# A change to a kernel

A Trainium2 kernel in raw Bass. Each change is traced through the code before it is run; then its result is given, and at the end why.

## The inputs

The reference program's inputs, by name, type and shape:

~~~text
x: float32 [4096, 256]
adj: float32 [4096, 4096]
L0_gnn_W: float32 [4, 64, 64]
L0_gnn_V: float32 [4, 2, 64, 1]
L0_gnn_enc_bn_gamma: float32 [256]
L0_gnn_enc_bn_beta: float32 [256]
L0_gnn_enc_mlp_W: float32 [256, 256]
L0_gnn_enc_mlp_b: float32 [256]
L0_gnn_enc_mlp_bn_gamma: float32 [256]
L0_gnn_enc_mlp_bn_beta: float32 [256]
L0_gnn_dec_mlp_W: float32 [256, 256]
L0_gnn_dec_mlp_b: float32 [256]
L0_gnn_dec_mlp_bn_gamma: float32 [256]
L0_gnn_dec_mlp_bn_beta: float32 [256]
~~~

## The kernel

This version passes the check below. Parts that the changes do not touch are left out, as marked.

~~~python
from contextlib import ExitStack
import concourse.bass as bass
from concourse import mybir
ALU = mybir.AluOpType
ACT = mybir.ActivationFunctionType
F32 = mybir.dt.float32
F16 = mybir.dt.float16
F8 = mybir.dt.float8e4
ds = bass.ds
P = 128
N = 4096
F = 256
H = 4
D = F // H
NT = N // P
NB = F // P
HP = 2
CH = 2048
NCH = N // CH
BK = 512
# ... lines 21 to 35 stand in the diff
def build(nc, xT, x, adjT, W, WT, V, enc_g, enc_b, encm_WT, encm_bias, encm_g, encm_b,
# ... lines 37 to 43 stand in the diff
        def sb(name, shape, dt=F32):
            return ctx.enter_context(nc.sbuf_tensor(name, shape, dt))
        def sem(name):
            return ctx.enter_context(nc.semaphore(name))
        vals = sb("vals", [P, NT, F])
        agg = sb("agg", [P, NB, N])
        ering = sb("ering", [P, RING, HP * CH])
# ... lines 51 to 56 stand in the diff
        vbd = sb("vbd", [P, NB, 2 * H])
        wenc = sb("wenc", [P, NB, F])
        wdec = sb("wdec", [P, NB, F])
        cols = sb("cols", [P, NB, 8])
        f2h = sb("f2h", [P, NT, H])
        dsm = sb("dsm", [P, 32])
        rsm = sb("rsm", [P, 32])
        ident = sb("ident", [P, P])
        ones16 = sb("ones16", [P, 2], F16)
        eps = sb("eps", [P, 2])
        stats = sb("stats", [P, NB, NC, 6])
        mv = sb("mv", [P, NB, 2])
        bnc = sb("bnc", [P, 3, NB, 4])
# ... lines 70 to 76 stand in the diff
        stage = io[:, 2048:6144].rearrange("p (s n) -> p s n", s=2)
        rden = io[:, 6144:8192]
        adjg_w = io[:, :].rearrange("p (s t n) -> p s t n", s=2, t=NT)
# ... lines 80 to 86 stand in the diff
        tmp_dec = f1b[:, :, :, :].rearrange("p a h (k n) -> p a (h k) n", n=BK)
        yc = ering[:, 0:2, :]
        xn = ering[:, 2:4, :].rearrange("p a (t f) -> p (a t) f", f=F)
        x1s = ering[:, 0:2, :].bitcast(F16).rearrange("p a (t c) -> p (a t) c", c=2 * F)
        dtmp = f1b[:, 0, :, :].rearrange("p h (k f) -> p (h k) f", f=F)
        utmp = f1b[:, 1, :, :].rearrange("p h (k f) -> p (h k) f", f=F)
        ybuf = agg[:, 0, :].rearrange("p (k f) -> p k f", f=F)
        s = {k: sem(k) for k in (
            "zeroed", "w_in", "mlp_in", "cols_in", "ident_set", "ones_set",
# ... lines 96 to 108 stand in the diff
        stage_in = [sem(f"stage_in{k}") for k in range(2)]
        adj_stored = [sem(f"adj_stored{k}") for k in range(RING)]
        adjg_in = [sem(f"adjg_in{k}") for k in range(2)]
        out_free = [sem(f"out_free{k}") for k in range(GT)]
        def first_visit(p):
            return p in (0, NB)
        def visit(p):
            return sum(first_visit(q) for q in range(p))
        def reload(p):
            return p - visit(p)
        def chunk(p):
            return (p % PASSES) // NB
# ... lines 121 to 147 stand in the diff
        @block.sync
        def _(sp):
            sp.wait_ge(s["zeroed"], 3)
            with nc.allow_non_contiguous_dma(reason="single columns of the small V"):
                for h in range(H):
                    rows, b, c = slice(D * (h % 2), D * (h % 2) + D), h // 2, D * (h % 2)
                    sp.dma_start(wtbd[rows, b, c:c + D], WT[h]).then_inc(s["w_in"], 16)
                    sp.dma_start(vbd[rows, b, h:h + 1], V[h, 0]).then_inc(s["w_in"], 16)
                    sp.dma_start(vbd[rows, b, H + h:H + h + 1], V[h, 1]).then_inc(s["w_in"], 16)
                    sp.dma_start(wm[rows, b, c:c + D], W[h]).then_inc(s["w_in"], 16)
# ... lines 158 to 164 left out
            def store_f1(c):
                sp.wait_ge(s["f1_copied"], (c + 1) * NC // NCH)
                sp.dma_start(f1_d[:, c * CH:(c + 1) * CH], f1row[:, c * CH:(c + 1) * CH])\
                    .then_inc(s["f1_stored"], 16)
                sp.wait_ge(s["f1_stored"], 16 * (c + 1))
            def load_f1(p):
                for h in range(HP):
                    src = f1_d[pair(p) * HP + h:pair(p) * HP + h + 1, chunk(p) * CH:(chunk(p) + 1) * CH]
                    sp.dma_start(f1b[:, p % 2, h, :], src.to_broadcast([P, CH])).then_inc(f1_in[p % 2], 16)
# ... lines 174 to 223 stand in the diff
                    sp.dma_start(den_d[pair(p) * HP + h:pair(p) * HP + h + 1, chunk(p) * CH:(chunk(p) + 1) * CH],
                                 rden[D * h:D * h + 1, :]).then_inc(s["den_stored"], 16)
                sp.wait_ge(s["den_stored"], 32 * (p + 1))
                for h in range(HP):
                    src = den_d[pair(p) * HP + h, chunk(p) * CH:(chunk(p) + 1) * CH]
                    sp.dma_start(dsm[D * h:D * h + D, :], src.rearrange("(q c) -> q c", c=32))\
# ... lines 230 to 238 left out
            def load_rec(p):
                for h in range(HP):
                    src = rec_d[pair(p) * HP + h:pair(p) * HP + h + 1, chunk(p) * CH:(chunk(p) + 1) * CH]
                    sp.dma_start(rden[D * h:D * h + D, :], src.to_broadcast([D, CH])).then_inc(s["rden_in"], 16)
            for p in range(2 * PASSES):
# ... lines 244 to 270 stand in the diff
            sp.wait_ge(s["e_used"], halves(2 * PASSES * NT))
            sp.dma_start(xn, x.rearrange("(t p) f -> p t f", p=P)).then_inc(s["xn_in"], 16)
            sp.wait_ge(s["agg_done"], 2 * PASSES)
            adj_v = adj8.rearrange("(t p) n -> p t n", p=P)
            def load_group(g, slot):
                sp.dma_start(adjg_w[:, slot, :, :], adj_v[:, :, ds(g * (GI // 4), GI // 4)]).then_inc(adjg_in[slot], 16)
            def store_group(g):
                for k in range(GT):
                    sp.wait_ge(s["y_ready"], GT * g + k + 1)
                    sp.dma_start(out[ds(g * GI + k * P, P), :], ybuf[:, k, :]).then_inc(out_free[k], 16)
            load_group(0, 0)
            load_group(1, 1)
            with sp.Fori(0, NG // 2 - 1) as gg:
                for v in range(2):
                    sp.wait_ge(s["u_full"], GT * (2 * gg + v + 1))
# ... lines 286 to 292 left out
        def _(pool):
# ... lines 294 to 299 left out
                               base=0, pattern=[[-1, P]], channel_multiplier=1).then_inc(s["ident_set"], 1)
            pool.memset(vx[:, :, :, :], 1.0).then_inc(s["ones_set"], 1)
            pool.memset(ones16[:, :], 1.0).then_inc(s["ones_set"], 1)
            pool.memset(eps[:, 0:1], EPS_BN).then_inc(s["ones_set"], 1)
# ... lines 304 to 321 stand in the diff
                        held(pool)
                        for h in range(HP):
                            pool.tensor_tensor(vd[:, h * D:(h + 1) * D], v[:, h * D:(h + 1) * D], his[h],
# ... lines 325 to 335 stand in the diff
                if p == PASSES:
                    pool.wait_ge(s["e_used"], halves(NT * PASSES))
                    pool.memset(vx[:, :, :, :], 0.0).then_inc(s["vx_zero"], 1)
                    pool.wait_ge(s["vx_zero"], 1)
                    pool.wait_ge(s["tr_copied"], NT // 2)
                steps(p, 0)
                with pool.Fori(1, ITS) as it:
                    steps(p, it)
# ... lines 344 to 379 stand in the diff
                act.activation(tmp[:, 0, slot + v, :], ps[:, bank + v, :], ACT.Exp, bias=b)
                act.activation(tmp[:, 1, slot + v, :], ps[:, bank + v, :], ACT.Relu, bias=b).then_inc(s[free], 1)
            def bn_sqrt(k):
                act.wait_ge(s["bn_mv"], k + 1)
                act.activation(bnc[:, k, :, 0], mv[:, :, 1], ACT.Sqrt, bias=eps[:, 0:1]).then_inc(s["bn_sd"], 1)
            def encoder():
# ... lines 386 to 394 left out
                with act.Fori(0, 2) as i:
                    for v in range(NC):
                        act.wait_ge(s["tr_full"], NC * i + v + 1)
# ... lines 398 to 426 left out
            def hi(g):
# ... lines 428 to 430 left out
            def lo(g):
                act.wait_ge(s["d_made"], g + 1)
                act.activation(x1s[:, 8 * g:8 * g + 8, F:2 * F], dtmp[:, 8 * (g % 2):8 * (g % 2) + 8, :],
                               ACT.Copy, scale=SCALE).then_inc(s["lo_made"], 1)
# ... lines 435 to 445 stand in the diff
            bn_sqrt(2)
            act.wait_ge(s["bn_step"], 4 * 3)
            for c in range(4):
                affine_out(c)
# ... lines 450 to 465 left out
            with act.Fori(0, NG) as g:
                for k in range(GT):
                    act.wait_ge(s["u_full"], GT * g + k + 1)
                    act.activation(utmp[:, k, :], ps[:, k, F:2 * F], ACT.Copy, scale=1.0 / SCALE)\
                        .then_inc(s["lo_scaled"], 1)
                    act.activation(degs[:, k, 0:1], ps[:, 4 + k, 0:1], ACT.Sqrt).then_inc(s["deg_sqrt"], 1)
                    act.wait_ge(s["y_step"], 3 * (GT * g + k) + 3)
# ... lines 473 to 475 left out
        def _(dve):
            dve.wait_ge(s["wv_done"], 1)
            dve.tensor_copy(wm[:, :, P:P + 2 * H],
                            ps[:, 0, 0:NB * 2 * H].rearrange("p (b c) -> p b c", b=NB)).then_inc(s["wv_copied"], 1)
            def f1_rows(c):
                for u in range(4):
                    dve.wait_ge(s["f1_full"], 4 * c + u + 1)
# ... lines 483 to 491 stand in the diff
                    for b in range(NB):
                        last = dve.tensor_scalar(f2h[:, ds(n, 1), b * HP:(b + 1) * HP],
                                                 bank[:, b:b + 1, P + H + b * HP:P + H + (b + 1) * HP],
# ... lines 495 to 554 stand in the diff
                    a = agg[rows, pair(p), chunk(p) * CH:(chunk(p) + 1) * CH].rearrange("p (k n) -> p k n", k=4)
                    banks = slice(4 * h, 4 * h + 4)
                    if p < PASSES:
                        dve.tensor_copy(a, ps[0:D, banks, :]).then_inc(s["evacuated"], 1)
                        dve.tensor_copy(rden[D * h:D * h + 1, :].rearrange("p (k n) -> p k n", k=4),
                                        ps[D:D + 1, banks, :]).then_inc(s["evacuated"], 1)
                    else:
                        k = HP * (p - PASSES) + h + 1
                        dve.tensor_scalar(a, ps[D * (1 - h):D * (1 - h) + D, banks, :], 1.0 / SCALE, None, ALU.mult)\
                            .then_inc(s["u_step"], 1)
                        dve.wait_ge(s["u_step"], k)
                        dve.tensor_tensor(a, ps[rows, banks, :], a, ALU.add).then_inc(s["evacuated"], 1)
            def reciprocals(p):
                dve.wait_ge(s["den_in"], 32 * (p + 1))
                dve.tensor_scalar(dsm[:, :], dsm[:, :], TINY, None, ALU.max).then_inc(s["rec_made"], 1)
                dve.wait_ge(s["rec_made"], 2 * p + 1)
                dve.reciprocal(rsm[:, :], dsm[:, :]).then_inc(s["rec_made"], 1)
            def normalise(p):
                dve.wait_ge(s["rden_in"], 32 * (p + 1))
                dve.wait_ge(s["evacuated"], evacuations(p))
                a = agg[:, pair(p), chunk(p) * CH:(chunk(p) + 1) * CH]
                if p < PASSES:
                    dve.tensor_tensor(a, a, rden[:, :], ALU.mult).then_inc(s["agg_done"], 1)
                    dve.wait_ge(s["agg_done"], p + 1)
                    for k in range(4):
                        c = chunk(p) * 4 + k
                        last = dve.bn_stats(stats[:, pair(p), c, :], agg[:, pair(p), c * BK:(c + 1) * BK])
                    return last
                dve.scalar_tensor_tensor(out=a, in0=a, scalar=1.0 / SCALE, in1=rden[:, :], op0=ALU.mult,
                                         op1=ALU.mult).then_inc(s["agg_done"], 1)
# ... lines 585 to 589 left out
            def bn_coefficients(k, gamma, beta):
                for b in range(NB):
                    last = dve.bn_aggr(mv[:, b, :], stats[:, b, :, :].rearrange("p c s -> p (c s)"))
                last.then_inc(s["bn_mv"], 1)
# ... lines 594 to 600 left out
            def h_piece(base, c, v, tmp, src, dst):
                for o in range(NB):
                    k, slot = base + 2 * c + o, 2 * v + o
# ... lines 604 to 613 left out
                    dve.bn_stats(stats[:, o, ds(c, 1), :], dst[:, o, cc]).then_inc(s["h_ready"], 1)
            def yc_piece(c, v):
                for o in range(NB):
                    k, slot = 2 * c + o, 4 + 2 * v + o
# ... lines 618 to 622 left out
                    dve.tensor_scalar(yc[:, o, ds(c * BK, BK)], r, -1.0, None, ALU.add).then_inc(s["yc_ready"], 1)
            def encoder():
                bn_coefficients(0, 0, 1)
                for cc in (slice(0, BK), slice(BK, N)):
                    for b in range(NB):
                        dve.tensor_scalar(agg[:, b, cc], agg[:, b, cc], bnc[:, 0, b, 1:2], bnc[:, 0, b, 3:4],
                                          ALU.mult, ALU.add).then_inc(s["xn_ready"], 1)
# ... lines 630 to 633 left out
                dve.wait_ge(s["h_ready"], 2 * NC)
                bn_coefficients(1, 3, 4)
                for c in range(NC):
                    for b in range(NB):
                        a = agg[:, b, c * BK:(c + 1) * BK]
                        dve.tensor_scalar(a, a, bnc[:, 1, b, 1:2], bnc[:, 1, b, 3:4], ALU.mult, ALU.add)\
                            .then_inc(s["em_ready"], 1)
            for p in range(2 * PASSES):
                if p == PASSES:
# ... lines 643 to 667 stand in the diff
            yc_piece(0, 0)
            with dve.Fori(0, NC // 2 - 1) as i:
                for v in range(2):
                    yc_piece(2 * i + v + 1, (v + 1) % 2)
                    h_piece(2 * NC, 2 * i + v, v, tmp_dec, yc, agg)
            yc_piece(NC - 1, 1)
            h_piece(2 * NC, NC - 2, 0, tmp_dec, yc, agg)
            h_piece(2 * NC, NC - 1, 1, tmp_dec, yc, agg)
            dve.wait_ge(s["h_ready"], 4 * NC)
            bn_coefficients(2, 6, 7)
            def sums(g):
                def tile_stats(j):
                    dve.wait_ge(s["sum_ready"], j + 1)
                    for t in range(2 * j, 2 * j + 2):
                        last = dve.bn_stats(lnst[:, t, :], vals[:, t, :])
                    return last
                for j in range(4 * g, 4 * g + 4):
                    dve.wait_ge(s["tr_full"], NT // 2 + j + 1)
# ... lines 686 to 693 left out
            def norm(g):
# ... lines 695 to 699 left out
                for t in range(8 * g, 8 * g + 8):
                    dve.tensor_scalar(vals[:, t, :], vals[:, t, :], lnmv[:, t, 0:1], lnsd[:, t, 1:2],
                                      ALU.subtract, ALU.mult).then_inc(s["x1_done"], 1)
            def rest(g):
# ... lines 704 to 707 left out
                dve.tensor_tensor(dtmp[:, 8 * (g % 2):8 * (g % 2) + 8, :], vals[:, t8, :], x1s[:, t8, 0:F],
                                  ALU.subtract).then_inc(s["d_made"], 1)
# ... lines 710 to 725 left out
            with dve.Fori(0, NG) as g:
                for k in range(GT):
# ... lines 728 to 747 left out
                    dve.scalar_tensor_tensor(out=utmp[:, k, :], in0=utmp[:, k, :], scalar=d[:, 6:7],
                                             in1=vals[:, ds(r, 1), :].rearrange("p a f -> p (a f)"),
                                             op0=ALU.mult, op1=ALU.add).then_inc(s["y_step"], 1)
# ... lines 751 to 756 left out
                    dve.reciprocal(lnsd[:, k, 1:2], degs[:, k, 7:8]).then_inc(s["fin_step"], 1)
                    dve.wait_ge(s["fin_step"], r + 1)
                    dve.wait_ge(out_free[k], 16 * g + 16)
                    dve.tensor_scalar(ybuf[:, k, :], utmp[:, k, :], lnmv[:, k, 0:1], lnsd[:, k, 1:2],
                                      ALU.subtract, ALU.mult).then_inc(s["y_ready"], 1)
        @block.tensor
        def _(pe):
            pe.wait_ge(s["w_in"], 16 * 4 * H)
            for b in range(NB):
                last = pe.matmul(ps[:, 0, b * 2 * H:(b + 1) * 2 * H], wtbd[:, b, :], vbd[:, b, :],
                                 start=True, stop=True)
            last.then_inc(s["wv_done"], 1)
            pe.wait_ge(s["wv_copied"], 1)
            def f1_rows(c):
                if c >= 4:
                    pe.wait_ge(s["f1_copied"], c - 3)
                if c % 2 == 0:
                    pe.wait_ge(x_in[c // 2], 16)
                for b in range(NB):
                    last = pe.matmul(ps[0:H, c % 4, :], wm[:, b, P:P + H], xTs[:, b, c * BK:(c + 1) * BK],
                                     start=(b == 0), stop=(b == NB - 1))
                last.then_inc(s["f1_full"], 1)
            for c in range(4):
                f1_rows(c)
            for n in range(NT):
                if n >= RING:
                    pe.wait_ge(s["xw_free"], n - RING + 1)
                if n % 8 == 0:
                    pe.wait_ge(x_in[n // 8], 16)
                for b in range(NB):
                    last = pe.matmul(ps[:, 4 + n % RING, b * (P + 2 * H):(b + 1) * (P + 2 * H)],
                                     xTs[:, b, n * P:(n + 1) * P], wm[:, b, :], start=True, stop=True)
                last.then_inc(s["xw_full"], 1)
            for c in range(4, NC):
                f1_rows(c)
# ... lines 792 to 828 stand in the diff
                    k = base + 2 * c + o
                    if k >= 4:
                        pe.wait_ge(s["z_free"], k - 3)
                    for b in range(NB):
                        last = pe.matmul(ps[:, k % 4, :], w[:, b, o * P:(o + 1) * P],
                                         src[:, b, c * BK:(c + 1) * BK], start=(b == 0), stop=(b == NB - 1))
                    last.then_inc(s["z_full"], 1)
            def transposes(c, bank):
                for q in range(2):
                    for t in range(2):
                        for b in range(NB):
                            n = 4 * c + 2 * q + t
                            last = pe.transpose(ps[:, bank + q, t * F + b * P:t * F + (b + 1) * P],
                                                agg[:, b, n * P:(n + 1) * P], ident[:, :])
                    last.then_inc(s["tr_full"], 1)
            for p in range(2 * PASSES):
                if p == PASSES:
                    pe.wait_ge(s["mlp_in"], 32)
                    pe.wait_ge(s["ident_set"], 2)
                    pe.wait_ge(s["evacuated"], evacuations(p - 1))
# ... lines 849 to 851 left out
                    pe.wait_ge(s["z_free"], 2 * NC)
# ... lines 853 to 857 left out
                    pe.wait_ge(s["tr_copied"], 2 * NC)
# ... lines 859 to 862 left out
            def y_chunk(c):
                pe.wait_ge(s["agg_done"], 2 * PASSES if c >= NC // NCH else 2 * PASSES - NB)
# ... lines 865 to 885 left out
            with pe.Fori(0, NG // 2) as gg:
                for v in range(2):
                    g = 2 * gg + v
                    pe.wait_ge(adjg_in[v], 16 * (gg + 1))
                    for k in range(GT):
                        pe.wait_ge(s["u_free"], GT * g + k + 1)
                        held(pe)
                        for t in range(NT):
# ... lines 894 to 897 left out
                            last = pe.matmul(ps[:, k, :], w, x1s[:, t, :], start=(t == 0), stop=(t == NT - 1))
# ... lines 899 to 924 left out
~~~

## The check

Each version is built for the chip and then run in the instruction-level simulator with its race detector on. The run must end, and the outputs must be finite and agree with the reference within bounds. A version can fail by a data race, a semaphore race, a deadlock, NaN or inf, wrong values, a read of memory that it has not written, or a refusal by the build. The simulator fills memory that was never written with NaN and refuses most reads of bytes that still belong to an earlier tile.

## Change 1, to the kernel above

~~~diff
--- before.py
+++ after.py
@@ -21,15 +21,17 @@
 NC = N // BK
 PASSES = NCH * NB
 RING = 4
-ITS = NT // RING
+CYCLE = 8
+ITS = NT // CYCLE
 EPS_BN = 1e-6
 EPS_LN = 1e-5
 EPS_NORM = 1e-12
 TINY = 1e-30
 SCALE = 2048.0
-STORED = 3
-SPLIT = 1
-MADE = RING - 1
+KEPT = [0, 3, 6]
+SPLIT = [2, 5]
+MADE = [u for u in range(CYCLE) if u not in KEPT]
+ALL = list(range(CYCLE))
 GI = 512
 NG = N // GI
 GT = GI // P
@@ -37,7 +39,7 @@
           decm_WT, decm_bias, decm_g, decm_b, out):
     adj8 = nc.dram_tensor("adj8", [N, N // 4], F32, kind="Internal").ap()
     f1_d = nc.dram_tensor("f1_d", [H, N], F32, kind="Internal").ap()
-    e_d = nc.dram_tensor("e_d", [PASSES * ITS * P, 2 * HP * CH], F16, kind="Internal").ap()
+    e_d = nc.dram_tensor("e_d", [PASSES * ITS * len(KEPT) * P, 2 * HP * CH], F16, kind="Internal").ap()
     den_d = nc.dram_tensor("den_d", [H, N], F32, kind="Internal").ap()
     rec_d = nc.dram_tensor("rec_d", [H, N], F32, kind="Internal").ap()
     with ExitStack() as ctx:
@@ -51,6 +53,7 @@
         f1b = sb("f1b", [P, 2, HP, CH])
         io = sb("io", [P, 8192])
         vx = sb("vx", [P, RING, HP, P])
+        vx16 = sb("vx16", [P, RING, 2 * P], F16)
         vd = sb("vd", [P, P])
         wm = sb("wm", [P, NB, P + 2 * H])
         wtbd = sb("wtbd", [P, NB, P])
@@ -70,7 +73,7 @@
         lnst = sb("lnst", [P, NT, 6])
         lnmv = sb("lnmv", [P, NT, 2])
         lnsd = sb("lnsd", [P, NT, 2])
-        degs = sb("degs", [P, GT, 8])
+        degs = dsm[:, :].rearrange("p (k c) -> p k c", k=GT)
         ps = ctx.enter_context(nc.psum_tensor("ps", [P, 8, BK], F32))
         mask_w = io[:, 0:RING * CH // 4].rearrange("p (s n) -> p s n", s=RING)
         mask = io[:, 0:RING * CH // 4].bitcast(F8).rearrange("p (s n) -> p s n", s=RING)
@@ -80,7 +83,6 @@
         adjg = io[:, :].bitcast(F8).rearrange("p (s t n) -> p s t n", s=2, t=NT)
         ering16 = ering[:, :, :].bitcast(F16)
         split16 = io[:, 2048:6144].bitcast(F16)
-        vx16 = vx[:, :, :, :].rearrange("p s h m -> p s (h m)").bitcast(F16)
         xTs = ering[:, 2:4, :]
         f1row = agg[0:H, 0, :]
         tmp_enc = io[:, 2048:6144].rearrange("p (a k n) -> p a k n", a=2, n=BK)
@@ -96,13 +98,13 @@
             "wv_done", "wv_copied", "xw_full", "xw_free", "f1_full", "f1_copied", "f1_stored",
             "tanh_done", "e_ready", "p_ready", "e_used", "vx_ready", "mask_conv",
             "evacuated", "den_stored", "den_in", "rec_made", "rec_stored", "rden_in", "agg_done",
-            "stats_done", "split_step", "e_split", "e_stored", "split_done", "vx_zero", "v_step",
+            "stats_done", "split_step", "hi_split", "lo_split", "hi_stored", "lo_stored", "split_done", "vx_zero", "v_step",
             "em_ready", "u_step", "bn_mv", "bn_sd", "bn_step", "xn_ready", "z_full", "z_free", "elu_step", "y_step0",
             "h_ready", "y_full", "y_free", "yc_ready", "tr_full", "tr_copied", "emb_ready",
             "xn_in", "sum_ready", "ln_aggr", "ln_sd", "ln_rec", "x1_done", "hi_made",
             "d_made", "lo_made", "u_full", "u_free", "lo_scaled", "deg_step", "deg_sqrt", "y_step",
             "y_sqrt", "y_ready", "fin_step", "held")}
-        e_loaded = sem("e_loaded")
+        e_loaded = [sem(f"e_loaded{k}") for k in range(RING)]
         x_in = [sem(f"x_in{k}") for k in range(4)]
         f1_in = [sem(f"f1_in{b}") for b in range(2)]
         mask_in = [sem(f"mask_in{k}") for k in range(RING)]
@@ -121,27 +123,46 @@
         def pair(p):
             return p % NB
         def tile_of(it, u):
-            return it * RING + u
+            return it * CYCLE + u
+        def first_it(it):
+            return isinstance(it, int) and it == 0
+        def very_first(p, it, u):
+            return p == 0 and first_it(it) and u < RING
+        def computed(p):
+            return ALL if p < PASSES else MADE
+        def in_slot(p, u):
+            return [v for v in computed(p) if v % RING == u % RING]
         def made(p, it, u):
             if p < PASSES:
                 return NT * p + tile_of(it, u) + 1
-            return NT * PASSES + MADE * (ITS * (p - PASSES) + it) + u + 1
-        def made_before(p, it, u):
-            if p == PASSES and isinstance(it, int) and it == 0:
-                return NT * p - RING + u + 1
-            return made(p, it, u) - (RING if p < PASSES else MADE)
+            return NT * PASSES + len(MADE) * (ITS * (p - PASSES) + it) + MADE.index(u) + 1
+        def kept(p, it, u):
+            return len(KEPT) * (ITS * (p % PASSES) + it) + KEPT.index(u) + 1
+        def splits(p, it, u):
+            return len(SPLIT) * (ITS * (p - PASSES) + it) + SPLIT.index(u) + 1
+        def loads(p, it, u):
+            if p < PASSES:
+                return reload(p) * NT // RING + it * CYCLE // RING + u // RING + 1
+            us = in_slot(p, u)
+            return reload(PASSES) * NT // RING + len(us) * (ITS * (p - PASSES) + it) + us.index(u) + 1
+        def loaded(p, it, u):
+            us = [v for v in KEPT if v % RING == u % RING]
+            return len(us) * (ITS * (p - PASSES) + it) + us.index(u) + 1
+        def before(p, it, u, us=None):
+            mine = us(p, u) if us else [u % RING, u % RING + RING]
+            if mine.index(u):
+                return p, it, mine[mine.index(u) - 1]
+            if first_it(it):
+                return p - 1, ITS - 1, (us(p - 1, u) if us else mine)[-1]
+            return p, it - 1, mine[-1]
         def halves(tiles, h=HP - 1):
             return HP * (tiles - 1) + h + 1
-        def computed(p, u):
-            return p < PASSES or u != STORED
         def hi_lo(p):
             if p < PASSES - 1:
                 return agg[:, 0, CH:N].bitcast(F16), agg[:, 1, CH:N].bitcast(F16)
             return stage[:, 0, :].bitcast(F16), stage[:, 1, :].bitcast(F16)
         def evacuations(p):
             return 4 * (p + 1) if p < PASSES else 4 * PASSES + 2 * (p + 1 - PASSES)
-        def very_first(p, it):
-            return p == 0 and isinstance(it, int) and it == 0
         def held(eng):
             eng.sem_inc(s["held"], 1)
         block = ctx.enter_context(nc.Block())
@@ -174,50 +195,55 @@
             store_f1(0)
             load_f1(0)
             load_f1(1)
-            def bring_adj(p, it):
-                for u in range(RING):
+            def bring_adj(p, it, us=ALL):
+                for u in us:
                     n = tile_of(it, u)
                     k = visit(p) * NT + n
-                    if not (very_first(p, it) and u < 2):
+                    if not (very_first(p, it, u) and u < 2):
                         sp.wait_ge(s["mask_conv"], k - 1)
                     sp.dma_start(stage[:, u % 2, :], adjT[ds(n * P, P), chunk(p) * CH:(chunk(p) + 1) * CH])\
                         .then_inc(stage_in[u % 2], 16)
                     if u > 0:
-                        store_adj8(p, n - 1, u - 1)
-                    if u == 1:
-                        store_e_before(p, it)
-                store_adj8(p, tile_of(it, RING - 1), RING - 1)
-            def store_adj8(p, n, slot):
+                        store_adj8(p, it, u - 1)
+                    if very_first(p, it, u) and u == 1:
+                        store_f1(1)
+                    if u - 2 in KEPT:
+                        store_e(p, it, u - 2)
+                    if u == CYCLE - 1:
+                        store_adj8(p, it, u)
+                        if u - 1 in KEPT:
+                            store_e(p, it, u - 1)
+            def store_adj8(p, it, u):
+                n = tile_of(it, u)
                 sp.wait_ge(s["mask_conv"], visit(p) * NT + n + 1)
-                sp.dma_start(adj8[ds(n * P, P), chunk(p) * CH // 4:(chunk(p) + 1) * CH // 4], mask_w[:, slot, :])\
-                    .then_inc(adj_stored[slot], 16)
-            def load_masks(p, it):
-                for u in range(RING):
-                    if computed(p, u):
-                        n = tile_of(it, u)
-                        sp.wait_ge(s["p_ready"], halves(made_before(p, it, u)))
-                        sp.dma_start(mask_w[:, u, :], adj8[ds(n * P, P), chunk(p) * CH // 4:(chunk(p) + 1) * CH // 4])\
-                            .then_inc(mask_in[u], 16)
-                store_e_before(p, it)
-                if p == PASSES and isinstance(it, int) and it == 0:
-                    sp.wait_ge(s["e_stored"], 32 * PASSES * ITS)
-                if p >= PASSES:
-                    load_e(p, it)
-            def store_e(p, it):
-                sp.wait_ge(s["e_split"], ITS * p + it + 1)
-                for a in range(2):
-                    sp.dma_start(e_d[ds((ITS * p + it) * P, P), a * HP * CH:(a + 1) * HP * CH], hi_lo(p)[a])\
-                        .then_inc(s["e_stored"], 16)
-            def load_e(p, it):
-                sp.wait_ge(s["e_used"], halves(NT * p + RING * it + STORED - RING + 1))
-                sp.dma_start(ering16[:, STORED, :], e_d[ds((ITS * (p - PASSES) + it) * P, P), :])\
-                    .then_inc(e_loaded, 16)
-            def store_e_before(p, it):
-                if isinstance(it, int) and it == 0:
-                    if 1 <= p <= PASSES:
-                        store_e(p - 1, ITS - 1)
-                elif p < PASSES:
-                    store_e(p, it - 1)
+                sp.dma_start(adj8[ds(n * P, P), chunk(p) * CH // 4:(chunk(p) + 1) * CH // 4],
+                             mask_w[:, u % RING, :]).then_inc(adj_stored[u % RING], 16)
+            def load_masks(p, it, us=ALL):
+                for u in us:
+                    n = tile_of(it, u)
+                    if u in computed(p):
+                        sp.wait_ge(s["p_ready"], halves(made(*before(p, it, u, in_slot))))
+                        sp.dma_start(mask_w[:, u % RING, :], adj8[ds(n * P, P), chunk(p) * CH // 4:(chunk(p) + 1) * CH // 4])\
+                            .then_inc(mask_in[u % RING], 16)
+                    else:
+                        load_e(p, it, u)
+                    if p < PASSES:
+                        if u - RING in KEPT:
+                            store_e(p, it, u - RING)
+                        if u == CYCLE - 1:
+                            for v in KEPT:
+                                if v >= RING:
+                                    store_e(p, it, v)
+            def store_e(p, it, u):
+                k = kept(p, it, u)
+                for a, (made_it, stored) in enumerate((("hi_split", "hi_stored"), ("lo_split", "lo_stored"))):
+                    sp.wait_ge(s[made_it], k)
+                    sp.dma_start(e_d[ds((k - 1) * P, P), a * HP * CH:(a + 1) * HP * CH], hi_lo(p)[a])\
+                        .then_inc(s[stored], 16)
+            def load_e(p, it, u):
+                sp.wait_ge(s["e_used"], halves(NT * p + tile_of(it, u) - RING + 1))
+                sp.dma_start(ering16[:, u % RING, :], e_d[ds((kept(p, it, u) - 1) * P, P), :])\
+                    .then_inc(e_loaded[u % RING], 16)
             def spread_den(p):
                 sp.wait_ge(s["evacuated"], evacuations(p))
                 for h in range(HP):
@@ -244,27 +270,29 @@
                 tiles = bring_adj if first_visit(p) else load_masks
                 if p == 1:
                     for k in range(RING):
-                        sp.wait_ge(adj_stored[k], 16 * ITS)
+                        sp.wait_ge(adj_stored[k], 16 * NT // RING)
                 if p == NB + 1:
                     for k in range(RING):
-                        sp.wait_ge(adj_stored[k], 32 * ITS)
-                tiles(p, 0)
-                if p == 0:
-                    store_f1(1)
+                        sp.wait_ge(adj_stored[k], 32 * NT // RING)
+                if p == PASSES:
+                    tiles(p, 0, (1, 2))
+                    for stored in ("hi_stored", "lo_stored"):
+                        sp.wait_ge(s[stored], 16 * kept(p - 1, ITS - 1, KEPT[-1]))
+                tiles(p, 0, (0, 3) if p == PASSES else ALL[:RING])
                 if 1 <= p <= PASSES:
                     spread_den(p - 1)
                 if p == PASSES:
                     spread_rec(p - 1)
+                tiles(p, 0, ALL[RING:])
                 if p > PASSES:
                     sp.wait_ge(s["agg_done"], p - 1)
                     load_rec(p - 1)
-                tiles(p, 1)
                 if 1 <= p < PASSES:
                     spread_rec(p - 1)
                 if 1 <= p and p + 1 < 2 * PASSES:
-                    sp.wait_ge(s["tanh_done"], halves(made(p - 1, ITS - 1, RING - 1 if p <= PASSES else MADE - 1)))
+                    sp.wait_ge(s["tanh_done"], halves(made(p - 1, ITS - 1, CYCLE - 1)))
                     load_f1(p + 1)
-                with sp.Fori(2, ITS) as it:
+                with sp.Fori(1, ITS) as it:
                     tiles(p, it)
             sp.wait_ge(s["agg_done"], 2 * PASSES - 1)
             load_rec(2 * PASSES - 1)
@@ -304,18 +332,19 @@
             pool.memset(eps[:, 1:2], EPS_LN).then_inc(s["ones_set"], 1)
             pool.wait_ge(s["ones_set"], 4)
             def steps(p, it):
-                for u in range(RING):
+                for u in ALL:
                     n = tile_of(it, u)
-                    m = NT * p + n
-                    if not very_first(p, it):
-                        pool.wait_ge(s["e_used"], halves(m - RING + 1))
+                    if not very_first(p, it, u):
+                        pool.wait_ge(s["e_used"], halves(NT * p + n - RING + 1))
                     v = vals[:, ds(n, 1), pair(p) * P:(pair(p) + 1) * P].rearrange("p a c -> p (a c)")
+                    w, w16 = vx[:, u % RING, :, :], vx16[:, u % RING, :]
                     if p < PASSES:
-                        pool.tensor_copy(vx[:, u, :, 0:D], v.rearrange("p (h d) -> p h d", h=HP))\
+                        pool.tensor_copy(w[:, :, 0:D], v.rearrange("p (h d) -> p h d", h=HP))\
                             .then_inc(s["vx_ready"], 1)
-                    elif u in (STORED, SPLIT):
-                        k = 2 * (ITS * (p - PASSES) + it) + (u > SPLIT)
-                        his = (vx16[:, u, 0:D], vx16[:, u, 3 * D:4 * D])
+                    elif u in KEPT + SPLIT:
+                        two = sorted(KEPT + SPLIT)
+                        k = len(two) * (ITS * (p - PASSES) + it) + two.index(u)
+                        his = (w16[:, 0:D], w16[:, 3 * D:4 * D])
                         for h in range(HP):
                             pool.tensor_copy(his[h], v[:, h * D:(h + 1) * D]).then_inc(s["v_step"], 1)
                         pool.wait_ge(s["v_step"], 4 * k + 2)
@@ -325,11 +354,11 @@
                                                ALU.subtract).then_inc(s["v_step"], 1)
                         pool.wait_ge(s["v_step"], 4 * k + 4)
                         held(pool)
-                        pool.tensor_scalar(vx16[:, u, D:3 * D], vd[:, :], SCALE, None, ALU.mult)\
+                        pool.tensor_scalar(w16[:, D:3 * D], vd[:, :], SCALE, None, ALU.mult)\
                             .then_inc(s["vx_ready"], 1)
                     else:
-                        pool.tensor_copy(vx[:, u, 0, 0:D], v[:, 0:D])
-                        pool.tensor_copy(vx[:, u, 1, D:P], v[:, D:P]).then_inc(s["vx_ready"], 1)
+                        pool.tensor_copy(w[:, 0, 0:D], v[:, 0:D])
+                        pool.tensor_copy(w[:, 1, D:P], v[:, D:P]).then_inc(s["vx_ready"], 1)
             for p in range(2 * PASSES):
                 if p == 0:
                     pool.wait_ge(s["xw_free"], NT)
@@ -344,36 +373,38 @@
         @block.scalar
         def _(act):
             def slot_free(p, it, u, h):
-                n = tile_of(it, u)
-                if very_first(p, it):
+                if very_first(p, it, u):
                     if u < 2:
-                        act.wait_ge(s["xw_free"], n + 1)
+                        act.wait_ge(s["xw_free"], u + 1)
                     else:
                         act.wait_ge(s["xw_free"], NT)
                         act.wait_ge(s["f1_copied"], NC)
-                elif u == SPLIT and p >= PASSES and not (p == PASSES and isinstance(it, int) and it == 0):
-                    act.wait_ge(s["split_done"], halves(ITS * (p - PASSES) + it, h))
-                else:
-                    act.wait_ge(s["e_used"], halves(NT * p + n - RING + 1, h))
-                    if u == STORED:
-                        act.wait_ge(s["e_split"], ITS * p + it)
-            def steps(p, it):
-                for u in range(RING):
-                    if computed(p, u):
+                    return
+                q, jt, v = before(p, it, u)
+                if q >= PASSES and v in SPLIT:
+                    act.wait_ge(s["split_done"], halves(splits(q, jt, v), h))
+                    return
+                act.wait_ge(s["e_used"], halves(NT * q + tile_of(jt, v) + 1, h))
+                if q < PASSES and v in KEPT:
+                    act.wait_ge(s["lo_split"], kept(q, jt, v))
+            def steps(p, it, us=ALL):
+                for u in us:
+                    if u in computed(p):
                         for h in range(HP):
                             k = pair(p) * HP + h
                             slot_free(p, it, u, h)
-                            act.activation(ering[:, u, h * CH:(h + 1) * CH], f1b[:, p % 2, h, :], ACT.Tanh,
+                            act.activation(ering[:, u % RING, h * CH:(h + 1) * CH], f1b[:, p % 2, h, :], ACT.Tanh,
                                            bias=f2h[:, ds(tile_of(it, u), 1), k], scale=0.5)\
                                 .then_inc(s["tanh_done"], 1)
                         for h in range(HP):
-                            e = ering[:, u, h * CH:(h + 1) * CH]
+                            e = ering[:, u % RING, h * CH:(h + 1) * CH]
                             act.wait_ge(s["tanh_done"], halves(made(p, it, u), h))
                             act.activation(e, e, ACT.Exp, scale=0.5).then_inc(s["e_ready"], 1)
             def elu_parts(k, v, full, free, room, bank, tmp, slot, bias):
                 act.wait_ge(s[full], k + 1)
                 if isinstance(k, int) and k == 0:
-                    act.wait_ge(s["e_stored"], 32 * PASSES * ITS)
+                    for stored in ("hi_stored", "lo_stored"):
+                        act.wait_ge(s[stored], 16 * kept(PASSES - 1, ITS - 1, KEPT[-1]))
                 if not (isinstance(k, int) and k < 4):
                     act.wait_ge(s[room], k - 3)
                 b = cols[:, v % 2, bias:bias + 1] if bias is not None else 0.0
@@ -435,11 +466,12 @@
             act.wait_ge(s["ones_set"], 4)
             for p in range(2 * PASSES):
                 act.wait_ge(f1_in[p % 2], 32 * (p // 2 + 1))
-                steps(p, 0)
+                steps(p, 0, ALL[:RING])
                 if p == PASSES:
                     act.wait_ge(s["cols_in"], 16 * 8)
                     bn_sqrt(0)
                     encoder()
+                steps(p, 0, ALL[RING:])
                 with act.Fori(1, ITS) as it:
                     steps(p, it)
             decoder()
@@ -483,9 +515,9 @@
                     dve.tensor_copy(agg[0:H, 0, (4 * c + u) * BK:(4 * c + u + 1) * BK], ps[0:H, u, :])\
                         .then_inc(s["f1_copied"], 1)
             f1_rows(0)
-            with dve.Fori(0, ITS) as it:
+            with dve.Fori(0, NT // RING) as it:
                 for u in range(RING):
-                    n = tile_of(it, u)
+                    n = it * RING + u
                     bank = ps[:, 4 + u, 0:NB * (P + 2 * H)].rearrange("p (b c) -> p b c", b=NB)
                     dve.wait_ge(s["xw_full"], n + 1)
                     dve.tensor_copy(vals[:, ds(n, 1), :].rearrange("p a (b c) -> p (a b) c", b=NB), bank[:, :, 0:P])
@@ -495,60 +527,69 @@
                                                  0.5, None, ALU.mult)
                     last.then_inc(s["xw_free"], 1)
             f1_rows(1)
-            def masks(p, it, us=range(RING)):
+            def masks(p, it, us=ALL):
                 for u in us:
-                    if not computed(p, u):
+                    if u not in computed(p):
                         continue
                     n = tile_of(it, u)
+                    slot = u % RING
                     if first_visit(p):
-                        dve.wait_ge(stage_in[u % 2], 16 * (visit(p) * NT // 2 + it * 2 + u // 2 + 1))
-                        if not very_first(p, it):
-                            dve.wait_ge(adj_stored[u], 16 * (visit(p) * ITS + it))
+                        dve.wait_ge(stage_in[u % 2], 16 * (visit(p) * NT // 2 + it * CYCLE // 2 + u // 2 + 1))
+                        if not very_first(p, it, u):
+                            dve.wait_ge(adj_stored[slot], 16 * (visit(p) * NT // RING + it * CYCLE // RING + u // RING))
                         held(dve)
-                        dve.tensor_copy(mask[:, u, :], stage[:, u % 2, :], saturate=False)\
+                        dve.tensor_copy(mask[:, slot, :], stage[:, u % 2, :], saturate=False)\
                             .then_inc(s["mask_conv"], 1)
                         dve.wait_ge(s["mask_conv"], visit(p) * NT + n + 1)
                     else:
-                        dve.wait_ge(mask_in[u], 16 * (reload(p) * ITS + it + 1))
+                        dve.wait_ge(mask_in[slot], 16 * loads(p, it, u))
                     for h in range(HP):
-                        e = ering[:, u, h * CH:(h + 1) * CH]
+                        e = ering[:, slot, h * CH:(h + 1) * CH]
                         dve.wait_ge(s["e_ready"], halves(made(p, it, u), h))
                         held(dve)
                         if p < PASSES:
-                            dve.tensor_tensor(e, e, mask[:, u, :], ALU.mult).then_inc(s["p_ready"], 1)
+                            dve.tensor_tensor(e, e, mask[:, slot, :], ALU.mult).then_inc(s["p_ready"], 1)
                         else:
-                            dve.scalar_tensor_tensor(out=e, in0=e, scalar=SCALE, in1=mask[:, u, :],
+                            dve.scalar_tensor_tensor(out=e, in0=e, scalar=SCALE, in1=mask[:, slot, :],
                                                      op0=ALU.mult, op1=ALU.mult).then_inc(s["p_ready"], 1)
-                    if p < PASSES and u == STORED:
-                        keep(p, it)
-                    if p >= PASSES and u == SPLIT and not (p == PASSES and isinstance(it, int) and it == 0):
-                        split(p, it)
-            def keep(p, it):
-                k = ITS * p + it
+                    if p < PASSES and u in KEPT:
+                        keep(p, it, u)
+                    if p >= PASSES and u in SPLIT and not (p == PASSES and first_it(it) and u < RING):
+                        split(p, it, u)
+            def keep(p, it, u):
+                k = kept(p, it, u)
                 hi, lo = hi_lo(p)
-                if not very_first(p, it):
-                    dve.wait_ge(s["e_stored"], 32 * k)
+                e = ering[:, u % RING, :]
+                first = p == 0 and first_it(it) and u == KEPT[0]
+                if first:
+                    dve.wait_ge(s["f1_copied"], NC)
+                    dve.wait_ge(s["f1_stored"], 32)
                 else:
-                    dve.wait_ge(s["f1_stored"], 32)
-                dve.wait_ge(s["p_ready"], halves(made(p, it, STORED)))
-                dve.tensor_scalar(hi, ering[:, STORED, :], SCALE, None, ALU.mult).then_inc(s["split_step"], 1)
-                dve.wait_ge(s["split_step"], k + 1)
-                dve.scalar_tensor_tensor(out=lo, in0=ering[:, STORED, :], scalar=SCALE, in1=hi,
-                                         op0=ALU.mult, op1=ALU.subtract).then_inc(s["e_split"], 1)
-            def split(p, it):
-                k = ITS * (p - PASSES) + it
-                parts = [(ering[:, SPLIT, h * CH:(h + 1) * CH], split16[:, h * CH:(h + 1) * CH],
+                    dve.wait_ge(s["hi_stored"], 16 * (k - 1))
+                dve.wait_ge(s["p_ready"], halves(made(p, it, u)))
+                dve.tensor_scalar(hi, e, SCALE, None, ALU.mult).then_inc(s["hi_split"], 1)
+                if not first:
+                    dve.wait_ge(s["lo_stored"], 16 * (k - 1))
+                dve.wait_ge(s["hi_split"], k)
+                dve.scalar_tensor_tensor(out=lo, in0=e, scalar=SCALE, in1=hi,
+                                         op0=ALU.mult, op1=ALU.subtract).then_inc(s["lo_split"], 1)
+            def split(p, it, u):
+                k = splits(p, it, u)
+                parts = [(ering[:, u % RING, h * CH:(h + 1) * CH], split16[:, h * CH:(h + 1) * CH],
                           split16[:, (HP + h) * CH:(HP + h + 1) * CH]) for h in range(HP)]
+                q, jt, v = before(p, it, u, lambda q, u: SPLIT)
                 for h, (e, hi, lo) in enumerate(parts):
-                    dve.wait_ge(s["p_ready"], halves(made(p, it, SPLIT), h))
-                    dve.wait_ge(s["e_used"], halves(NT * p + RING * it + SPLIT - RING + 1, h))
+                    dve.wait_ge(s["p_ready"], halves(made(p, it, u), h))
+                    if q >= PASSES:
+                        dve.wait_ge(s["e_used"], halves(NT * q + tile_of(jt, v) + 1, h))
                     dve.tensor_copy(hi, e).then_inc(s["split_step"], 1)
                 for h, (e, hi, lo) in enumerate(parts):
-                    dve.wait_ge(s["split_step"], PASSES * ITS + HP * k + h + 1)
+                    dve.wait_ge(s["split_step"], halves(k, h))
                     dve.tensor_tensor(lo, e, hi, ALU.subtract).then_inc(s["split_done"], 1)
             def evacuate(p):
                 if p == PASSES - 2:
-                    dve.wait_ge(s["e_stored"], 32 * ITS * (p + 1))
+                    for stored in ("hi_stored", "lo_stored"):
+                        dve.wait_ge(s[stored], 16 * kept(p, ITS - 1, KEPT[-1]))
                 for h in range(HP):
                     dve.wait_ge(s["e_used"], halves(NT * (p + 1), h))
                     rows = slice(D * h, D * h + D)
@@ -643,25 +684,26 @@
                     evacuate(p - 1)
                     masks(p, 0, (0, 1))
                     reciprocals(p - 1)
-                    masks(p, 0, (2,))
+                    masks(p, 0, (2, 3))
                     normalise(p - 1).then_inc(s["stats_done"], 1)
                     dve.wait_ge(s["stats_done"], 1)
                     dve.wait_ge(s["cols_in"], 16 * 8)
                     encoder()
-                    split(p, 0)
-                elif p:
+                    for u in SPLIT:
+                        if u < RING:
+                            split(p, 0, u)
+                else:
                     masks(p, 0, (0,))
-                    evacuate(p - 1)
+                    if p:
+                        evacuate(p - 1)
                     masks(p, 0, (1, 2, 3))
-                else:
-                    masks(p, 0)
+                masks(p, 0, (4, 5, 6, 7))
                 if 1 <= p < PASSES:
                     reciprocals(p - 1)
                 masks(p, 1)
-                masks(p, 2)
-                if 1 <= p and p != PASSES:
+                if p >= 1 and p != PASSES:
                     normalise(p - 1)
-                with dve.Fori(3, ITS) as it:
+                with dve.Fori(2, ITS) as it:
                     masks(p, it)
             evacuate(2 * PASSES - 1)
             normalise(2 * PASSES - 1)
@@ -792,37 +834,36 @@
             pe.wait_ge(s["xw_free"], NT)
             pe.wait_ge(s["f1_copied"], NC)
             def steps(p, it):
-                for u in range(RING):
-                    n = tile_of(it, u)
-                    m = NT * p + n
+                for u in ALL:
+                    slot = u % RING
                     fixed = isinstance(it, int)
-                    start, stop = fixed and it == 0 and u == 0, fixed and it == ITS - 1 and u == RING - 1
-                    pe.wait_ge(s["vx_ready"], m + 1)
-                    if not computed(p, u):
-                        pe.wait_ge(e_loaded, 16 * (ITS * (p - PASSES) + it + 1))
+                    start, stop = fixed and it == 0 and u == 0, fixed and it == ITS - 1 and u == CYCLE - 1
+                    pe.wait_ge(s["vx_ready"], NT * p + tile_of(it, u) + 1)
+                    if u not in computed(p):
+                        pe.wait_ge(e_loaded[slot], 16 * loaded(p, it, u))
                     for h in range(HP):
-                        if p >= PASSES and u == SPLIT:
-                            pe.wait_ge(s["split_done"], halves(ITS * (p - PASSES) + it + 1, h))
-                        elif computed(p, u):
+                        if p >= PASSES and u in SPLIT:
+                            pe.wait_ge(s["split_done"], halves(splits(p, it, u), h))
+                        elif u in computed(p):
                             pe.wait_ge(s["p_ready"], halves(made(p, it, u), h))
                         if start and p % PASSES:
-                            before = evacuations(p - 1) - evacuations(p - 2) if p > 1 else 4
-                            pe.wait_ge(s["evacuated"], evacuations(p - 1) - (HP - 1 - h) * before // HP)
+                            before_it = evacuations(p - 1) - evacuations(p - 2) if p > 1 else 4
+                            pe.wait_ge(s["evacuated"], evacuations(p - 1) - (HP - 1 - h) * before_it // HP)
                         for c in range(4):
                             bank = ps[:, 4 * h + c, :]
                             at = h * CH + c * BK
                             if p < PASSES:
-                                last = pe.matmul(bank[0:D + 1, :], vx[:, u, h, 0:D + 1], ering[:, u, at:at + BK],
+                                last = pe.matmul(bank[0:D + 1, :], vx[:, slot, h, 0:D + 1], ering[:, slot, at:at + BK],
                                                  start=start, stop=stop)
-                            elif u not in (SPLIT, STORED):
-                                last = pe.matmul(bank, vx[:, u, h, :], ering[:, u, at:at + BK],
+                            elif u not in KEPT + SPLIT:
+                                last = pe.matmul(bank, vx[:, slot, h, :], ering[:, slot, at:at + BK],
                                                  start=start, stop=stop)
                             else:
-                                parts = ering16[:, u, :] if u == STORED else split16
+                                parts = ering16[:, slot, :] if u in KEPT else split16
                                 for a in range(2):
-                                    last = pe.matmul(bank, vx16[:, u, h * P:(h + 1) * P],
+                                    last = pe.matmul(bank, vx16[:, slot, h * P:(h + 1) * P],
                                                      parts[:, a * HP * CH + at:a * HP * CH + at + BK],
-                                                     start=start, stop=stop and a == 1)
+                                                     start=start and a == 0, stop=stop and a == 1)
                         last.then_inc(s["e_used"], 1)
             def z_chunk(w, src, c, base):
                 for o in range(NB):
~~~

### Trace

1. Hunks in order.
 - Constants: CYCLE=8, ITS=4, KEPT=[0,3,6], SPLIT=[2,5], MADE=[1,2,4,5,7].
 - `e_d` grows to PASSES*ITS*3*P = 4·4·3·128 rows.
 - New `vx16` SBUF tile, [P,4,256] F16; the old alias of `vx` goes. `degs` becomes a view of `dsm`.
 - Semaphores `e_split`/`e_stored` become hi/lo pairs; `e_loaded` becomes four.
 - Index helpers are rewritten.
 - sync: `bring_adj`, `load_masks`, `store_e`, `load_e`, order of the pass loop.
 - pool: `w`, `w16`. scalar: `slot_free`, `steps`, `elu_parts`. vector: `masks`, `keep`, `split`, `evacuate`, pass loop. tensor: `steps`, with `start and a == 0`.

2. Space. NC=8, NB=2, GT=4. `vx16` adds 4·256·2 = 2048 bytes per partition; `degs` frees 4·8·4 = 128. Net +1920. The large tiles are vals 32768, agg 32768, ering 4·4096·4=65536, f1b 32768, io 32768: 196608. Small: vx 4096, vx16 2048, vd 512, wm 2·136·4=1088, wtbd 1024, vbd 64, wenc 2048, wdec 2048, cols 64, f2h 512, dsm 128, rsm 128, ident 512, ones16 4, eps 8, stats 2·8·6·4=384, mv 16, bnc 96, lnst 768, lnmv 256, lnsd 256: 16060. Total 212668. The Trainium skill's SBUF page gives about 208 KiB usable, or about 212,800. That leaves about 160 bytes, and before the change it was 210748. Each tile padded to 32 bytes would add roughly 24+28+24+16 = 92 for ones16, eps and mv, still under. No other sb() line is seen: lines 51 to 56 and 70 to 76 stand in the diff, and the lines between are printed. The sum fits, narrowly.

3. `degs` over `dsm`: dsm is [P,32], k=4 gives c=8, the old shape. Last dsm use is `reciprocals(2*PASSES-1)`; is there one? `reciprocals(p-1)` runs for p in 1..PASSES only, so the last is p=3. `degs` is used in the final loop, and the DVE reads of dsm finish before `rec_made` and the rest. Closed.

4. `vx16` initial bytes: who writes them? `steps` writes 0:D and 3D:4D (heads) and D:3D (remainder), so all 256 columns before `vx_ready`. For `vx16[:, slot, h*P:(h+1)*P]`: h=0 gives hi0, lo0; h=1 gives lo1, hi1. In `evacuate`, rows D*h hold hi and D*(1-h) hold the scaled low, as before. `vx` is zeroed at p==PASSES, then MADE minus SPLIT writes [h=0,0:D],[h=1,D:P]. Slots of u=1,4,7 are 1,0,3, all covered by the memset. The full-precision result goes to the same rows and zero goes to the others. Closed.

5. vx reuse waits: pool waits `e_used >= halves(NT*p+n-3)` = 2(m-3), i.e. tile m-4's both heads. Slot u%4 was last used by m-4. Closed. `very_first` covers u<4 only, so u=4 waits tile 0.

6. Pool `v_step` counts: two=sorted([0,2,3,5,6]), 5 per it, k=5(it)+index; each adds 2+2. The 4k+2 and 4k+4 follow. `vd` reuse: the next tensor_tensor into vd comes after the tensor_scalar that read it; the same queue is strict FIFO and the elements line up by partition. The preceding code had the same vd with consecutive kept/split tiles separated; now u=2,3 are adjacent and 5,6 too. Is a WAR possible between `tensor_scalar(w16, vd)` of u=2 and the `tensor_tensor(vd)` of u=3? Between them are a wait on `e_used`, two copies and a `v_step` wait. The `e_used` wait for u=3 is on tile m-4 and does not follow from u=2's `vx_ready`. The copies' `v_step` increments come from later instructions on the same in-order engine. Previously u=1 then u=3 had u=2's copy between, and the same `v_step` wait before the rewrite. Each GpSimd core handles its own partitions in program order, so core k reads vd before rewriting it. It closes for hardware, and the earlier order had the same single-engine pair.

7. `made` numbering. First half: 32p+n+1. Second: 128+5(4(p-4)+it)+MADE.index(u)+1. ACT emits tanh per computed tile in the same order. With p=4, it=0: u=1,2 before `encoder`, 4,5,7 after. 5 per it. Does `tanh_done` get increments elsewhere? None printed. `made(p-1, ITS-1, CYCLE-1)` with u=7 is in MADE. Good.

8. `before(p,it,u)`, no us: mine=[u%4,u%4+4]. u=5 returns (p,it,1); u=1, it=0 returns (p-1,3,5); a loop `it` gives it-1. `slot_free`: q>=4 and v in SPLIT (2 or 5) waits `split_done`; the e tile has been split out, so ering can be rewritten then. Split at q=4, it=0, v=2 is `splits`=2·0+0+1=1. For KEPT v with q>=4, e_used of that tile means the loaded half was read. For q<4 kept, `lo_split` as well; keep reads ering, and hi is earlier on DVE. Is ordering with in-place `e_used` correct for split with h? ACT writes half h after `split_done` halves(k,h): half h's lo is done. Lo of h=0 reads e0; fine, as hi of both were earlier.

9. ering slots in the second half. Loaded tile u=0 to slot 0, 3 to slot 3, 6 to slot 2. `load_e` waits `e_used` of tile m-4, both heads. For u=6 the previous slot-2 tile is u=2, split: is e_used of u=2 after `split_done`? PE waits split_done for both h before use, and split_done h=1 follows h=0. Closed. For p=4,u=0: previous tile p=3,u=4, not kept. u=3: previous is p=3,u=7, not kept. u=6: u=2 at p=4. At p=5, u=0: previous u=4 made. Closed. `ering16[:, slot, :]` is 2·4096=8192 fp16 and `e_d` width 2·2·2048=8192. Match.

10. `loaded`: slot 0 us=[0], slot 3 [3], slot 2 [6]: one per it, 4(p-4)+it+1. Two loads on one semaphore overlap? The next load in that slot waits e_used of a later tile, after PE waited on this load. Closed.

11. `loads` for mask_in: p<4: reload·8+2it+u//4+1. Visits are p=0,2; reload(1)=0, reload(3)=3-2=1, reload(4)=2. p=1 8 loads per slot, p=3 another 8, base for p>=4 is 16. in_slot: slot 0 [4], slot 1 [1,5], slot 2 [2], slot 3 [7]. base+len(4(p-4)+it)+index+1. Right. Mask reload wait: `before(...,in_slot)`; at p=4,u=1: us(3,1)=[1,5] gives tile (3,3,5). u=4 at p=4: us(3,4)=[0,4], last 4. For p=1 u=0: (0,3,4). `p_ready` at that tile. Closed. p=2 bring_adj into mask: DVE writes mask after waiting `adj_stored` count visit·8+2it+u//4: visit(2)=1, u=0 → 8. The mask read in p=1 by DVE is earlier on DVE and covered by the later `p_ready` waits in keep, but p=1 loads by DMA must have ended: DVE waited them. Good. For p=1 loads, adj_stored 16·8 waited; p=3 waits 32·8=256=16·16. Good.

12. stage_in: per parity 4 per it: it·4+u//2+1, plus visit·16. Good. Stage write for tile n waits `mask_conv` k-1, i.e. tile n-2 converted. At p=0 u=2: k-1=1. Stage at p=2,u=0: k=32, waits 31. But `stage` as hi_lo only at p=3; fine. p=2 begins while `rden` at 6144..8192 is separate. io 0..2048 is mask (4·512). Good.

13. hi_lo(p<3): agg[:,0,2048:4096] and agg[:,1,2048:]. agg chunk 1 is written by passes 2,3; p=2's evacuation happens in pass 3 at `evacuate(2)`. pair(p)=p%2, chunk=p//2. `evacuate(p==2)` waits hi/lo stored kept(2,3,6)=3·(8+3)+3=36, ·16. f1row sits in agg[0:H,0,:]: keep at u=0 of p=0 waits f1_copied 8, f1_stored 32. store_f1(1) is issued in `bring_adj` at u==1 after stage loads.
 Deadlock question: DVE at p=0,it 0,u=0 reaches keep and waits f1_stored 32. sync: u=0 stage load; u=1: k-1=0 wait trivial, load, store_adj8(0) waits mask_conv 1 (DVE set before keep), then store_f1(1), needs f1_copied 8 (done). Then DVE proceeds. Closed. `load_f1(0)` uses chunk 0; `load_f1(1)` chunk 0. Chunk 1 is loaded later. Closed.

14. sync at u=2 onwards: u=2 waits mask_conv 1, load, store_adj8(1) waits mask_conv 2, then store_e(u=0). DVE tile 1 needs stage_in only. Then store_e(0). DVE at keep(u=3) waits hi_stored 16; sync has it issued after mask_conv 2. Sync at u=5 issues store_e(3), at u=7 after store_adj8 issues store_e(6); u-2=5 is not kept. At u=7, `store_adj8(p,it,7)` waits DVE tile 7, which comes after keep(6), which waits hi_stored of u=3, issued at u=5. Fine. Next it: keep(0) waits store of 6, issued. Closed.

15. load_masks stores at p=1: u=4 issues load of u=4 waiting p_ready of tile u=0, then store_e(0). u=7 loads (p_ready of u=3), store_e(3), store_e(6). Keep(3) on DVE waits hi_stored for k-1=u 0: sync has reached u=4's store? It needs load u=4 waiting p_ready tile 0: done. keep(6) waits store of 3 at u=7: load u=7 needs p_ready(3). Good. But between `ALL[:RING]` and `ALL[RING:]`, sync runs `spread_den(p-1)`, waiting `evacuated`; DVE evacuates after masks(p,0,(0,)) and before (1,2,3). masks u=0 includes keep(0), which waits stores through the previous pass, issued. Then spread_den waits den_stored, needing no keep. OK. Then spread_rec waits rec_made 2(p), DVE reciprocals after masks 4..7. Keep(6) needs store(3), issued at u=7 before spread_rec. Closed. At p=1 the remaining wait `tanh_done` for p-1 and load_f1(p+1), fine: load_f1 is not needed until p+1. masks(p,1) follows reciprocals; normalise waits rden_in, load_rec after spread_rec for p<4: in lines left out likely in `spread_rec`. Sync iteration 1 masks come after load_f1. DVE masks(1) needs them; no dependency back. For p>PASSES: load_rec(p-1) waits agg_done p-1, i.e. normalise(p-2), done earlier. DVE normalise(p-1) after masks(p,1). Closed.

16. p=3 hi_lo in `stage`, io 2048..6144: previous user is p=2 bring_adj. Keep(3,0,0) writes hi in stage[0]: DVE conversion of stage is earlier on DVE with mask_conv waits. Waits hi_stored of all earlier. Closed. At p=4 `split16` is the same io range, and tmp_enc too. elu_parts k==0 waits for stores to 48·16. The first split is after encoder at p=4. Sync at p=4: tiles (1,2), then waits both stored 768, then (0,3). `store_e` was issued by p=3 u=7. Closed.

17. p=4 deadlock: sync loads (1,2) wait p_ready of (3,3,5),(3,3,6). Masks(4,0,(0,1)) process u=1; u=0 skipped. masks (2,3) process 2. spread_den(3) waits evacuate(3), which waits e_used of 128; spread_rec(3) waits reciprocals, before masks (2,3); fine. Sync then tiles 4..7: u=4 load waits p_ready (3,3,4); u=5 waits p_ready(4,0,1); u=6 load_e waits e_used tile 2 of p=4, after PE's encoder. u=7 p_ready. Nothing DVE does before the encoder needs these. But `load_f1(5)` follows, fine. ACT: steps(4,0,0..3), encoder, 4..7. The encoder uses xn on agg, not ering. ACT u=4 waits e_used of u=0 at p=4. PE reaches steps after transposes. u=5 waits e_used u=1. Closed. Pool: at p=4 waits tr_copied 16 before steps, and PE waits vx_ready. Consistent with NT//2.

18. split ordering. `before` with lambda SPLIT: u=5 → (p,it,2): waits e_used of u=2 so split16 is free. u=2,it=0 → (p-1,3,5); q<4 skipped at p=4. u=2 later waits e_used of the preceding u=5. Per h, hi of h waits e_used h of that tile: PE reads split16 h parts of hi and lo. DVE hi h and lo h then written. Does that deadlock? masks(4,0,(4..7)) at u=5 waits PE use of u=2, which needs vx and u=0,1; available. Then u=7's mask after split. PE u=3 needs its load and `vx_ready` only. Closed. `split_step` at halves(k,h): formerly offset by keep's increments, now keep uses hi_split. Two per split: 2(k-1)+h+1. Right: it is incremented only in split.

19. DVE WAR on `split16` after the first split: DVE waits `e_used` per h before it rewrites, and PE waits `split_done` per h before it reads. Good. At p=5, evacuate(4) sits after masks(5,0,(0,)), which skips u=0 entirely: DVE goes to evacuate(4), waiting e_used of all pass 4, including PE u=7: no later DVE need. PE p=5 h start waits evacuated. ACT p=5 u=1 waits split_done of (4,3,5). Fine. Bank conflict question: with `start` at PE on h=0 while DVE evacuates h=1: banks 0..3 vs 4..7. `before_it` = 2 for p>5; p=5: evacuations(4)-evacuations(3)=18-16=2; h=0 waits 17. But for p>=4 evacuate h reads banks 4h.. only. Good. p=4: p%PASSES=0, start unwaited here but PE waits evacuations(3) and the encoder.

20. Start with parts: u=0 kept, `start and a == 0` only, so lo accumulates onto hi. `stop`: u=7 is made, `fixed and it==ITS-1`. In the tensor pass loop, left out here, the trips are presumably steps(p,0), Fori(1,ITS-1), steps(p,ITS-1); it uses ITS. F16 and F32 matmuls accumulate in one bank, as before. Operand widths: bank [P,512], parts slice 512. Closed.

21. Fori with ITS=4: sync Fori(1,4), act Fori(1,4), pool Fori(1,ITS), DVE Fori(2,4). `kept(p,it,u)` with register it is affine: `3*(4*(p%4)+it)+i+1`. `before(p,it-1)` affine. `made(*before(...))` fine. `it * CYCLE // RING`: `it*8//4` on a register expression, floor division, and `it * CYCLE // 2`. The old code used `it * 2` and never divided a register value; `tiles` with a Fori register reach `loads` for p<4 and `stage_in`. Whether the builder's expression supports // is not shown, so the verdict does not rest on it. `first_it` handles registers by isinstance, and `very_first` too.

22. hi WAR in keep: hi is rewritten when hi_stored reaches k-1; but lo's earlier op read hi, same engine before, and its completion? lo of k-1 reads hi while hi of k may start: DVE between has wait `hi_stored` only (not lo). Between them stand other DVE ops: masks of u+1 tiles, whose mask multiply waits are on ACT. `p_ready` of the current tile, waited at the head of keep, comes from DVE operations later than lo k-1, so its completion follows. Closed. The mask of u=6 in place and `e_used` by PE read only. The hi_stored and lo_stored counters: two DMAs at a time on one? Next store waits hi_split k, which waits hi_stored 16(k-1). One in flight each. Closed, and that explains the pair of semaphores.

23. `e_used` reads vs keep: `lo_split` wait guards ACT at slot reuse by tile u+4. ACT p=3 u=6,it=3 kept, next in slot 2 is p=4,u=2: before → (3,3,6), waits lo_split. For slot 0 the load at p=4 u=0 follows u=4. For slot reuse at p<4 ACT u=4 waits lo_split of u=0. DVE keep(0) at p=1 waits stores of p=0. Closed.

24. Weighing. Counters, slots and buffers all close. The riskiest new access is the one split16 buffer shared by u=2 and u=5, closed by `dve.wait_ge(s["e_used"], halves(NT * q + tile_of(jt, v) + 1, h))`; after it stand the tight space sum and `//` on a loop register. The forecast is a pass, with the build as the residual risk.

Verdict before the run: it passes the check (chance of passing: 75 in 100).

### Result

The version failed with a data race.

~~~text
RaceCondition: Single-core race (core 0)
WRITE(ering) without proper synchronization with prior op READ(ering) which is PE instruction #1211, but this WRITE is only synchronized with PE instructions through #1210.
Prior Instruction I-12164 :  PE Matmult out=[dt.float32@ps_set+2048:[[4096, 128], [1, 512]]] in=[dt.float16@ering_set+2048:[[32768, 128], [1, 512]], dt.float16@vx16_set+128:[[1024, 128], [1, 128]]] start_tensor_calc=True stop_tensor_calc=False tile_size=(128, 128) tile_position=(0, 0) 
Current Instruction I-5635 : ACT Activation wait:S[e_used]>=257 out=[dt.float32@ering_set:[[16384, 128], [1, 2048]]] in=[dt.float32@f1b_set:[[8192, 128], [1, 2048]], dt.float32@f2h_set+16:[[128, 128], [4, 1]], 0.5, 0] func=ActivationFunctionType.Tanh  update:S[tanh_done]++1
~~~

## Trying a fix

The ACT line writes slot 0, float32 elements 0 to 2047, or bytes 0 to 8191. Its count 257 is `halves(NT * 4 + 1, 0)`: p=4, it=0, u=4, h=0, with u=0 before it. The PE line reads float16 elements 2048 to 2559, bytes 4096 to 5119, with `vx16` offset 128 and bank 4: u=0, h=1, hi part. In a loaded tile both heads' hi parts fill the first float32 half, so head 0's `e_used` frees neither half. The trace's step 8 missed this. The change set it off by letting computed tiles follow loaded ones in a slot, while `slot_free` kept `h`. After a kept tile of the second passes, both heads' uses must be awaited. `slot_free` covers u=4, u=7 and the next u=2; `load_e` already waits for both.

~~~diff
--- before.py
+++ after.py
@@ -385,5 +385,6 @@
                     act.wait_ge(s["split_done"], halves(splits(q, jt, v), h))
                     return
-                act.wait_ge(s["e_used"], halves(NT * q + tile_of(jt, v) + 1, h))
+                last_use = HP - 1 if q >= PASSES and v in KEPT else h
+                act.wait_ge(s["e_used"], halves(NT * q + tile_of(jt, v) + 1, last_use))
                 if q < PASSES and v in KEPT:
                     act.wait_ge(s["lo_split"], kept(q, jt, v))
~~~

For u=4 the wait becomes 258, after both heads of u=0 have read slot 0; u=7 and the next u=2 are covered alike. The tensor engine's h=1 step on the loaded tile needs nothing from the later tanh, so no cycle appears, and no count or space changes. Left-out lines and a later fault hidden behind this early stop in pass 4 are the remaining risk; the other slots, loads and split waits recount cleanly. Chance of passing: 82 in 100.

The patched version passed the check.

The patched version passed the simulator, which confirms the layout reading; it was not run on a chip. The patch cures the fault. It gives up only the overlap of head 0's tanh with head 1's matmuls on a loaded tile, an overlap that was never safe. The one run had all successors of loaded tiles together, so u=7 and the next u=2 were not tested apart from u=4. The run reported no fault at any other place.

## Why change 1 failed

The deciding rule is that a wait for part of a tile's use may free only bytes that no later reader of that tile still needs. The PE's `parts[:, a * HP * CH + at:...]` puts hi of both heads before lo of both heads, so no half of the slot belongs to one head.

In the passing kernel slot 3 (`STORED`) was never computed in these passes, so no Tanh overwrote a loaded tile.

The Trainium skill's "Trainium Architecture — The Big Picture" calls unsynchronised concurrent access a real hazard, so a chip could feed tanh bits to head 1's matmuls (not run).

The trace in hindsight. Step 8 went wrong. It closed `act.wait_ge(s["e_used"], halves(NT * q + tile_of(jt, v) + 1, h))` with "e_used of that tile means the loaded half was read", assuming that an fp32 half h holds only head h's data. That is true for computed tiles, not for a loaded one.

Step 9 had the slot as 8192 fp16 elements but did not place hi and lo of each head in it. Setting `a * HP * CH + h * CH` at 2 bytes beside `h * CH` at 4 bytes would have shown the overlap. The contrast with `load_e`, which uses the default `halves(...)` and so waits for both heads, was also printed.

Step 24's "Counters, slots and buffers all close" falls with it.

Two smaller slips did not matter to the result. Step 2's padding for `ones16`, `eps` and `mv` is 28+24+16 = 68 bytes, not 92, and the space still fits. Step 21 names `tiles`, but the divisions of a loop register that it means, in `loads` and in the `stage_in` wait, are reached from `masks` on the vector engine.

To carry over. When a change lets a slot alternate between two layouts or dtypes, lay both out in bytes and check that what orders the next write, partial-progress waits included, covers every earlier reader of the bytes that it touches.
